# A change to a kernel

A Trainium2 kernel in raw Bass for eight cores. Each change is traced through the code before it is run; then its result is given, and at the end why.

## The inputs

From the reference program:

~~~python
kernel_name = 'mk_prb_d1_jaxref_2048_e792ce'
def setup_inputs(seed: int = 0):
    np.random.seed(seed)
    _w = jnp.asarray
    def _L0_attn_setup():
        import jax, jax.numpy as jnp
        import numpy as np
        BSZ, T, D, N, R = (2, 2048, 2048, 16, 128)
        key = jax.random.key(seed)
        ks = jax.random.split(key, 5)
        x = jax.random.normal(ks[0], (BSZ, T, D), dtype=jnp.float32)
        W_xproj = jax.random.normal(ks[1], (R + 2 * N, D), dtype=jnp.float32) * 0.02
        W_dt = jax.random.normal(ks[2], (D, R), dtype=jnp.float32) * 0.02
        b_dt = jnp.exp(jax.random.uniform(ks[3], (D,), minval=np.log(0.001), maxval=np.log(0.1)).astype(jnp.float32))
        A_log = jax.random.normal(ks[4], (D, N), dtype=jnp.float32) * 0.01
        D_param = jnp.ones((D,), dtype=jnp.float32)
        return {'x': x, 'W_xproj': W_xproj, 'W_dt': W_dt, 'b_dt': b_dt, 'A_log': A_log, 'D_param': D_param}
    _L0_attn_in = _L0_attn_setup()
    def _L0_ffn_setup():
        import jax, jax.numpy as jnp
        import numpy as np
        @jax.custom_vjp
        def ste_sign(x):
            return jnp.sign(x)
        def _ste_fwd(x):
            return (jnp.sign(x), None)
        def _ste_bwd(_, g):
            return (g,)
        ste_sign.defvjp(_ste_fwd, _ste_bwd)
        D_MODEL = 2048
        D_HIDDEN = 8192
        key = jax.random.key(seed)
        k_x, k_up, k_dn = jax.random.split(key, 3)
        x = jax.random.normal(k_x, (2, 2048, D_MODEL), dtype=jnp.float32)
        up_weight = jax.random.normal(k_up, (D_HIDDEN, D_MODEL), dtype=jnp.float32) * 0.02
        down_weight = jax.random.normal(k_dn, (D_MODEL, D_HIDDEN), dtype=jnp.float32) * 0.02
        up_scale = jnp.ones((D_HIDDEN,), dtype=jnp.float32)
        down_scale = jnp.ones((D_MODEL,), dtype=jnp.float32)
        output_scale = jnp.ones((1,), dtype=jnp.float32)
        return {'x': x, 'up_weight': up_weight, 'down_weight': down_weight, 'up_scale': up_scale, 'down_scale': down_scale, 'output_scale': output_scale}
    _L0_ffn_in = _L0_ffn_setup()
    _d = {
        "L0_attn_x": _L0_attn_in["x"],
        "L0_attn_W_xproj": _L0_attn_in["W_xproj"],
        "L0_attn_W_dt": _L0_attn_in["W_dt"],
        "L0_attn_b_dt": _L0_attn_in["b_dt"],
        "L0_attn_A_log": _L0_attn_in["A_log"],
        "L0_attn_D_param": _L0_attn_in["D_param"],
        "L0_ffn_up_weight": _L0_ffn_in["up_weight"],
        "L0_ffn_down_weight": _L0_ffn_in["down_weight"],
        "L0_ffn_up_scale": _L0_ffn_in["up_scale"],
        "L0_ffn_down_scale": _L0_ffn_in["down_scale"],
        "L0_ffn_output_scale": _L0_ffn_in["output_scale"],
    }
    _x0 = _d["L0_attn_x"]
    _d["L0_attn_x"] = jax.random.normal(jax.random.fold_in(jax.random.key(seed), 1), (16, 2048, 2048), dtype=_x0.dtype)
    del _x0
    return _d
~~~

## The kernel

This version passes the check below.

~~~python
import numpy as np
import ml_dtypes
from contextlib import ExitStack
import concourse.bass as bass
import concourse.mybir as mybir
from concourse.bass_utils import run_bass_kernel_spmd
F32 = mybir.dt.float32
BF16 = mybir.dt.bfloat16
AF = mybir.ActivationFunctionType
ALU = mybir.AluOpType
AX = mybir.AxisListType
B_CORE = 2
T = 2048
D = 2048
N = 16
HID = 8192
TT = 512
NT = (B_CORE * T) // TT
SEQ = T // TT
NDC = D // 128
NJ = HID // 128
UPT = NJ + 64
STEPS = NT * NDC
NPOS = STEPS * N
NU = NT * UPT
LA = 3
LB = 4
NWR = 3
NLD = 3
P0 = 6
class Sem:
    def __init__(self, stack, nc, name):
        self.h = stack.enter_context(nc.semaphore(name))
        self.name = name
        self.n = 0
def build_nc():
    nc = bass.Bass("TRN2", target_bir_lowering=False)
    def dram(name, shape, dt, kind):
        return nc.dram_tensor(name, shape, dt, kind=kind).ap()
    x_d = dram("x", [B_CORE * T, D], F32, "ExternalInput")
    wx_d = dram("wx", [128, NDC * 160], F32, "ExternalInput")
    wdt_d = dram("wdt", [128, D], F32, "ExternalInput")
    alog_d = dram("alog", [128, NDC * N], F32, "ExternalInput")
    bdt_d = dram("bdt", [128, NDC], F32, "ExternalInput")
    dpar_d = dram("dpar", [128, NDC], F32, "ExternalInput")
    usc_d = dram("usc", [128, NJ], F32, "ExternalInput")
    dsc_d = dram("dsc", [128, NDC], F32, "ExternalInput")
    osc_d = dram("osc", [128, 1], F32, "ExternalInput")
    w_d = dram("w", [UPT, 128, 2048], F32, "ExternalInput")
    idf_d = dram("identf", [128, 128], F32, "ExternalInput")
    idb_d = dram("identb", [128, 128], BF16, "ExternalInput")
    cv_d = dram("cvals", [128, 3], F32, "ExternalInput")
    out_d = dram("out", [B_CORE * T, D], F32, "ExternalOutput")
    scr_w = dram("scr_w", [UPT, 128, 2048], BF16, "Internal")
    scr_x = dram("scr_x", [NT, NDC, 128, TT], BF16, "Internal")
    scr_bc = dram("scr_bc", [NT, 32 * TT], BF16, "Internal")
    scr_z = dram("scr_z", [B_CORE * T, D], F32, "Internal")
    stk = ExitStack()
    def sb(name, shape, dt):
        return stk.enter_context(nc.sbuf_tensor(name, shape, dt))
    def pst(name, shape, dt):
        return stk.enter_context(nc.psum_tensor(name, shape, dt))
    with stk:
        xn = sb("xn", [128, NDC * TT], BF16)
        bct = sb("bct", [128, 32 * TT], BF16)
        hid = sb("hid", [128, NJ * TT], BF16)
        h_t = sb("h", [128, 4 * TT], F32)
        acc = sb("acc", [128, 2 * 4 * TT], F32)
        Bu = sb("Bu", [128, LB * TT], F32)
        delta = sb("delta", [128, 2 * TT], F32)
        u_t = sb("u", [128, TT], F32)
        xc = sb("xc", [128, 2 * TT], BF16)
        ld = sb("ld", [128, NLD * 1024], F32)
        xnt = sb("xnt", [128, 2 * 512], BF16)
        dx = sb("dx", [128, TT], F32)
        xz = sb("xz", [128, 2 * TT], F32)
        zf = sb("zf", [128, 2 * TT], F32)
        f_t = sb("f", [128, TT], F32)
        wr = sb("wr", [128, NWR * 2048], BF16)
        wx_sb = sb("wx_sb", [128, NDC * 160], BF16)
        wdt_sb = sb("wdt_sb", [128, D], BF16)
        negA = sb("negA", [128, NDC * N], F32)
        st = sb("st", [128, NDC * N], F32)
        dr = sb("dr", [128, 2 * TT], BF16)
        bc = sb("bc", [32, TT], BF16)
        bdt_sb = sb("bdt_sb", [128, NDC], F32)
        dpar_sb = sb("dpar_sb", [128, NDC], F32)
        usc_sb = sb("usc_sb", [128, NJ], F32)
        dsos = sb("dsos", [128, NDC], F32)
        osc_sb = sb("osc_sb", [128, 1], F32)
        cv_sb = sb("cv_sb", [128, 3], F32)
        idf = sb("idf", [128, 128], F32)
        idb = sb("idb", [128, 128], BF16)
        ln = sb("ln", [128, 64], F32)
        ps_dA = pst("ps_dA", [128, LA * 512], F32)
        ps_f = pst("ps_f", [128, 2 * 512], F32)
        ps_m = pst("ps_m", [128, 512], F32)
        ps_z = pst("ps_z", [128, 512], F32)
        ps_o = pst("ps_o", [128, 512], F32)
        ps_tr = ps_m[:, 0:256].bitcast(BF16)
        def sem(name):
            return Sem(stk, nc, name)
        s_cst = sem("s_cst")
        s_pe, s_act, s_dve, s_pool = sem("s_pe"), sem("s_act"), sem("s_dve"), sem("s_pool")
        s_ld = [sem(f"s_ld{i}") for i in range(NLD)]
        s_wr = [sem(f"s_wr{i}") for i in range(NWR)]
        s_ws = [sem(f"s_ws{i}") for i in range(NWR)]
        s_xs, s_bs = sem("s_xs"), sem("s_bs")
        s_xc = [sem("s_xc0"), sem("s_xc1")]
        s_bct = [sem(f"s_bct{i}") for i in range(4)]
        s_xz = [sem("s_xz0"), sem("s_xz1")]
        s_zs = [sem("s_zs0"), sem("s_zs1")]
        s_zf = [sem("s_zf0"), sem("s_zf1")]
        s_os = [sem("s_os0"), sem("s_os1")]
        PE, ACT, DVE, POOL, SP = nc.tensor, nc.scalar, nc.vector, nc.gpsimd, nc.sync
        held = {}
        def need(eng, *tokens):
            for t in tokens:
                if t is None:
                    continue
                s, v = t
                key = (id(eng), s.name)
                if held.get(key, 0) < v:
                    eng.wait_ge(s.h, v)
                    held[key] = v
        def done(instr, s, k=1):
            instr.then_inc(s.h, k)
            s.n += k
            return (s, s.n)
        def dma(to, of, s):
            return done(SP.dma_start(to, of), s, 16)
        tk = {}
        def past(name, i):
            return tk[name, i] if i >= 0 else None
        tk["wx0"] = dma(ld[:, 0:2048], wx_d[:, 0:2048], s_cst)
        dma(ld[:, 2048:2560], wx_d[:, 2048:2560], s_cst)
        dma(negA[:, :], alog_d[:, :], s_cst)
        dma(bdt_sb[:, :], bdt_d[:, :], s_cst)
        dma(dpar_sb[:, :], dpar_d[:, :], s_cst)
        dma(usc_sb[:, :], usc_d[:, :], s_cst)
        dma(dsos[:, :], dsc_d[:, :], s_cst)
        dma(osc_sb[:, :], osc_d[:, :], s_cst)
        dma(cv_sb[:, :], cv_d[:, :], s_cst)
        dma(idf[:, :], idf_d[:, :], s_cst)
        tk["cst"] = dma(idb[:, :], idb_d[:, :], s_cst)
        ACT.add_instruction(mybir.InstLoadActFuncSet(
            name=nc.get_next_instruction_name(), act_func_set_id=6, ins=[], outs=[]))
        need(ACT, tk["cst"])
        tk["wx"] = done(ACT.copy(wx_sb[:, :], ld[:, 0:2560]), s_act)
        need(SP, tk["wx"])
        tk["wdt_ld"] = dma(ld[:, 0:2048], wdt_d[:, :], s_cst)
        t = done(ACT.activation(negA[:, :], negA[:, :], AF.Exp), s_act)
        need(ACT, t)
        done(ACT.mul(negA[:, :], negA[:, :], cv_sb[:, 2:3]), s_act)
        done(ACT.mul(dsos[:, :], dsos[:, :], osc_sb[:, 0:1]), s_act)
        need(ACT, tk["wdt_ld"])
        tk["wdt"] = done(ACT.copy(wdt_sb[:, :], ld[:, 0:2048]), s_act)
        need(ACT, tk["wdt"])
        hooks = {}
        def at(pos, fn):
            hooks.setdefault(pos, []).append(fn)
        jobs = []
        def job(pos, src, use):
            jobs.append((pos, len(jobs), src, use))
        def set_jobs():
            jobs.sort()
            for i, (pos, _, src, use) in enumerate(jobs):
                slot = i % NLD
                buf = ld[:, slot * 1024:(slot + 1) * 1024]
                def load(i=i, slot=slot, buf=buf, src=src):
                    need(SP, tk["ld_free", i - NLD] if i >= NLD else tk["wdt"])
                    tk["ld", i] = dma(buf, src, s_ld[slot])
                def run(i=i, buf=buf, use=use):
                    need(ACT, tk["ld", i])
                    tk["ld_free", i] = use(buf)
                if i < NLD:
                    at(-1000, load)
                else:
                    at(jobs[i - NLD][0], load)
                at(pos, run)
        def plan_ln(k, base):
            def stat(ts, hf):
                def use(buf):
                    c = ts * 2 + hf
                    need(ACT, past("ln_free", k - 1), tk.get("junk"))
                    t = done(ACT.activation(xnt[:, 0:1024], buf, AF.Square,
                                            accum_out=ln[:, c:c + 1]), s_act)
                    need(ACT, t)
                    tk["junk"] = done(ACT.activation(xnt[:, 0:1024], buf, AF.Copy,
                                                     accum_out=ln[:, 8 + c:9 + c]), s_act)
                    return tk["junk"]
                return use
            for i in range(8):
                ts, hf = i // 2, i % 2
                row = k * TT + ts * 128
                job(base + 84 + 6 * i, x_d[row:row + 128, hf * 1024:(hf + 1) * 1024],
                    stat(ts, hf))
            def chain0():
                need(POOL, tk["junk"])
                a = ln[:, 0:16].rearrange("p (c h) -> p c h", h=2)
                tk["ln_sum"] = done(POOL.tensor_tensor(ln[:, 16:24], a[:, :, 0], a[:, :, 1],
                                                       ALU.add), s_pool)
            def chain1():
                need(ACT, tk["ln_sum"])
                done(ACT.mul(ln[:, 24:28], ln[:, 20:24], -1.0 / D), s_act)
                t = done(ACT.mul(ln[:, 28:32], ln[:, 16:20], 1.0 / D), s_act)
                need(ACT, t)
                tk["ln_m2"] = done(ACT.activation(ln[:, 32:36], ln[:, 24:28], AF.Square), s_act)
            def chain2():
                need(POOL, tk["ln_m2"])
                tk["ln_var"] = done(POOL.tensor_tensor(ln[:, 36:40], ln[:, 28:32], ln[:, 32:36],
                                                       ALU.subtract), s_pool)
            def chain3():
                need(ACT, tk["ln_var"])
                t = done(ACT.activation(ln[:, 40:44], ln[:, 36:40], AF.Ln,
                                        bias=cv_sb[:, 0:1]), s_act)
                need(ACT, t)
                tk["ln_rstd"] = done(ACT.activation(ln[:, 44:48], ln[:, 40:44], AF.Exp,
                                                    scale=cv_sb[:, 1:2]), s_act)
            def chain4():
                need(POOL, tk["ln_rstd"])
                tk["ln_nmr"] = done(POOL.tensor_tensor(ln[:, 48:52], ln[:, 24:28], ln[:, 44:48],
                                                       ALU.mult), s_pool)
            for i, fn in enumerate((chain0, chain1, chain2, chain3, chain4)):
                at(base + 130 + 2 * i, fn)
            spots = [base + 144 + 16 * a + b for a in range(6) for b in (7, 11, 15)]
            def norm(j, buf):
                ts, hf = j // 2, j % 2
                for e in range(2):
                    i = 2 * j + e
                    need(ACT, tk["ln_nmr"], tk["junk"], past("xT", 16 * k + i - 2))
                    tk["xnt", k, i] = done(ACT.activation(
                        xnt[:, e * 512:(e + 1) * 512], buf[:, e * 512:(e + 1) * 512],
                        AF.Identity, scale=ln[:, 44 + ts:45 + ts],
                        bias=ln[:, 48 + ts:49 + ts]), s_act)
                tk["ln_free", k] = tk["xnt", k, 2 * j + 1]
                return tk["xnt", k, 2 * j + 1]
            for j in range(8):
                ts, hf = j // 2, j % 2
                row = k * TT + ts * 128
                job(spots[2 * j] - 2, x_d[row:row + 128, hf * 1024:(hf + 1) * 1024],
                    lambda buf, j=j: norm(j, buf))
            def trans(i):
                need(PE, tk["xnt", k, i], tk.get("m_free"), tk["cst"])
                e = i % 2
                for b in range(4):
                    ins = PE.transpose(ps_tr[:, b * 128:(b + 1) * 128],
                                       xnt[:, e * 512 + b * 128:e * 512 + (b + 1) * 128],
                                       idb[:, :])
                tk["xT", 16 * k + i] = done(ins, s_pe)
            def evict(i):
                ts, g = i // 4, i % 4
                need(ACT, tk["xT", 16 * k + i], past("mm", (k - 1) * UPT + 63),
                     past("xs", k - 1), past("xz_mm", k - 1))
                to = xn[:, :].rearrange("p (c t) -> p c t", c=NDC)[
                    :, g * 4:(g + 1) * 4, ts * 128:(ts + 1) * 128]
                tk["m_free"] = tk["xT_ev", k] = done(
                    ACT.copy(to, ps_tr[:, 0:512].rearrange("p (a b) -> p a b", a=4)), s_act)
            for i in range(16):
                at(spots[i], lambda i=i: trans(i))
                at(spots[i] + 2, lambda i=i: evict(i))
            def xstore():
                need(SP, tk["xT_ev", k])
                tk["xs", k] = dma(scr_x[k].rearrange("c p t -> p c t"),
                                  xn[:, :].rearrange("p (c t) -> p c t", c=NDC), s_xs)
            def proj(lo, hi, to):
                need(PE, tk["xT_ev", k], tk["wx"], tk.get("m_free"))
                for c in range(NDC):
                    ins = PE.matmul(to, wx_sb[:, c * 160 + lo:c * 160 + hi],
                                    xn[:, c * TT:(c + 1) * TT],
                                    start=(c == 0), stop=(c == NDC - 1))
                tk["xz_mm", k] = done(ins, s_pe)
            def get_dr():
                need(ACT, tk["xz_mm", k], past("dmm", 16 * (k - 1) - 1))
                tk["m_free"] = tk["dr", k] = done(
                    ACT.copy(dr[:, (k % 2) * TT:(k % 2 + 1) * TT], ps_m[:, :]), s_act)
            def get_bc():
                need(ACT, tk["xz_mm", k], past("bs", k - 1))
                tk["m_free"] = tk["bc", k] = done(ACT.copy(bc[:, :], ps_m[0:32, :]), s_act)
            def bstore():
                need(SP, tk["bc", k])
                tk["bs", k] = dma(scr_bc[k].rearrange("(r t) -> r t", r=32), bc[:, :], s_bs)
            p = spots[15]
            at(p + 3, xstore)
            at(p + 3, lambda: proj(128, 160, ps_m[0:32, :]))
            at(p + 5, get_bc)
            at(p + 6, bstore)
            at(p + 7, lambda: proj(0, 128, ps_m[:, :]))
            at(p + 9, get_dr)
        def load_bct(k, i):
            if k > 0:
                last = 16 * (16 * k - 1) + (i % 2) * 8 + 7
                need(SP, tk["Bu", last] if i < 2 else tk["w", last])
            need(SP, tk["bs", k])
            tk["bct", k, i] = dma(bct[:, i * 4096:(i + 1) * 4096],
                                  scr_bc[k, i * 4096:(i + 1) * 4096].partition_broadcast(128),
                                  s_bct[i])
        def load_xc(s):
            k, c = divmod(s, NDC)
            need(SP, tk["xs", k], past("dx", s - 2), past("u", s - 2))
            tk["xc", s] = dma(xc[:, (s % 2) * TT:(s % 2 + 1) * TT], scr_x[k, c], s_xc[s % 2])
        def delta_mm(s):
            k, c = divmod(s, NDC)
            need(PE, tk["dr", k], tk["wdt"], tk.get("m_free"))
            tk["dmm", s] = done(PE.matmul(ps_m[:, :], wdt_sb[:, c * 128:(c + 1) * 128],
                                          dr[:, (k % 2) * TT:(k % 2 + 1) * TT],
                                          start=True, stop=True), s_pe)
        def dslot(s):
            return delta[:, (s % 2) * TT:(s % 2 + 1) * TT]
        def softplus(s):
            c = s % NDC
            need(ACT, tk["dmm", s], past("u", s - 2))
            tk["m_free"] = done(ACT.activation(dslot(s), ps_m[:, :], AF.Exp,
                                               bias=bdt_sb[:, c:c + 1]), s_act)
            need(ACT, tk["m_free"])
            tk["delta", s] = done(ACT.activation(dslot(s), dslot(s), AF.Ln, bias=1.0), s_act)
        def get_u(s):
            need(POOL, tk["delta", s], tk["xc", s], past("Bu", N * s - 1))
            tk["u", s] = done(POOL.tensor_tensor(u_t[:, :], dslot(s),
                                                 xc[:, (s % 2) * TT:(s % 2 + 1) * TT],
                                                 ALU.mult), s_pool)
        def get_dx(s):
            c = s % NDC
            need(ACT, tk["xc", s], past("zT", s - 1))
            tk["dx", s] = done(ACT.activation(dx[:, :], xc[:, (s % 2) * TT:(s % 2 + 1) * TT],
                                              AF.Identity, scale=dpar_sb[:, c:c + 1]), s_act)
        def get_dA(g):
            s, n = divmod(g, N)
            col = (s % NDC) * N + n
            need(ACT, tk["delta", s], past("scan", g - LA))
            b = g % LA
            tk["dA", g] = done(ACT.activation(ps_dA[:, b * 512:(b + 1) * 512], dslot(s), AF.Exp,
                                              scale=negA[:, col:col + 1]), s_act)
        def get_Bu(g):
            s, n = divmod(g, N)
            k = s // NDC
            need(POOL, tk["u", s], tk["bct", k, n // 8], past("scan", g - LB))
            b = g % LB
            tk["Bu", g] = done(POOL.tensor_tensor(Bu[:, b * TT:(b + 1) * TT], u_t[:, :],
                                                  bct[:, n * TT:(n + 1) * TT], ALU.mult), s_pool)
        def scan(g):
            s, n = divmod(g, N)
            k, c = divmod(s, NDC)
            col = c * N + n
            need(DVE, tk["dA", g], tk["Bu", g], past("w", g - 4))
            first = 0.0
            if k % SEQ:
                need(DVE, tk["st", g - N * NDC])
                first = st[:, col:col + 1]
            a, b, i = g % LA, g % LB, n % 4
            tk["scan", g] = done(DVE.tensor_tensor_scan(
                h_t[:, i * TT:(i + 1) * TT], ps_dA[:, a * 512:(a + 1) * 512],
                Bu[:, b * TT:(b + 1) * TT], first, ALU.mult, ALU.add), s_dve)
        def after_four(g):
            s, n = divmod(g, N)
            k, c = divmod(s, NDC)
            q = n // 4
            ac = acc[:, (s % 2) * 2048:(s % 2 + 1) * 2048]
            need(DVE, tk["scan", g])
            if k % SEQ != SEQ - 1:
                t = done(DVE.tensor_copy(
                    st[:, c * N + 4 * q:c * N + 4 * q + 4],
                    h_t[:, :].rearrange("p (n t) -> p n t", n=4)[:, :, TT - 1]), s_dve)
                for i in range(4):
                    tk["st", g - 3 + i] = t
                need(DVE, t)
            need(DVE, tk["bct", k, 2 + q // 2], past("zT", s - 2))
            C = bct[:, (16 + 4 * q) * TT:(20 + 4 * q) * TT]
            t = done(DVE.tensor_tensor(ac if q == 0 else h_t[:, :], h_t[:, :], C, ALU.mult),
                     s_dve)
            if q:
                need(DVE, t)
                t = done(DVE.tensor_tensor(ac, ac, h_t[:, :], ALU.add), s_dve)
            for i in range(4):
                tk["w", g - 3 + i] = t
            tk["acc", s] = t
        def load_xz(s):
            k, c = divmod(s, NDC)
            need(SP, past("zs", s - 2))
            tk["xz", s] = dma(
                xz[:, (s % 2) * TT:(s % 2 + 1) * TT].rearrange("p (b c) -> p b c", b=4),
                x_d[k * TT:(k + 1) * TT, c * 128:(c + 1) * 128].rearrange(
                    "(b p) c -> p b c", p=128), s_xz[s % 2])
        def z_trans(s):
            need(PE, tk["acc", s], tk["dx", s], past("z_add", s - 1), tk["cst"])
            ac = acc[:, (s % 2) * 2048:(s % 2 + 1) * 2048]
            src = [dx[:, :]] + [ac[:, i * TT:(i + 1) * TT] for i in range(4)]
            for i, a in enumerate(src):
                for b in range(4):
                    ins = PE.matmul(ps_z[:, b * 128:(b + 1) * 128], a[:, b * 128:(b + 1) * 128],
                                    idf[:, :], start=(i == 0 and b == 0), stop=(i == 4),
                                    is_transpose=True, skip_group_check=True)
            tk["zT", s] = done(ins, s_pe)
        def z_add(s):
            need(DVE, tk["zT", s], tk["xz", s])
            sl = xz[:, (s % 2) * TT:(s % 2 + 1) * TT]
            tk["z_add", s] = done(DVE.tensor_tensor(sl, sl, ps_z[:, :], ALU.add), s_dve)
        def z_store(s):
            k, c = divmod(s, NDC)
            need(SP, tk["z_add", s])
            tk["zs", s] = dma(
                scr_z[k * TT:(k + 1) * TT, c * 128:(c + 1) * 128].rearrange(
                    "(b p) c -> p b c", p=128),
                xz[:, (s % 2) * TT:(s % 2 + 1) * TT].rearrange("p (b c) -> p b c", b=4),
                s_zs[s % 2])
        def unit_pos(m):
            return P0 + 2 * m
        def wslot(m):
            return wr[:, (m % NWR) * 2048:(m % NWR + 1) * 2048]
        def sign_half(m, hf):
            def use(buf):
                need(ACT, past("mm", m - NWR), past("ws", m - NWR))
                tk["sg", m, hf] = done(
                    ACT.sign(wslot(m)[:, hf * 1024:(hf + 1) * 1024], buf), s_act)
                return tk["sg", m, hf]
            return use
        def w_store(m):
            need(SP, tk["sg", m, 0], tk["sg", m, 1])
            tk["ws", m] = dma(scr_w[m], wslot(m), s_ws[m % NWR])
        def w_load(m):
            need(SP, tk["mm", m - NWR], tk["ws", m % UPT])
            if m - NWR < UPT:
                need(SP, tk["ws", m - NWR])
            tk["wl", m] = dma(wslot(m), scr_w[m % UPT], s_wr[m % NWR])
        bank = {"n": 0}
        def unit(m):
            k, j = divmod(m, UPT)
            if k == 0:
                need(PE, tk["sg", m, 0], tk["sg", m, 1])
            else:
                need(PE, tk["wl", m])
            W = wslot(m)
            up = j < NJ
            q = (j - NJ) % 4
            if up or q == 0:
                need(PE, past("ps_free", bank["n"] - 2))
                tk["bank", m] = bank["n"] % 2
                tk["use", m] = bank["n"]
                bank["n"] += 1
            else:
                tk["bank", m] = tk["bank", m - 1]
                tk["use", m] = tk["use", m - 1]
            b = tk["bank", m]
            if up:
                need(PE, tk["xT_ev", k])
            else:
                need(PE, tk["relu", k * UPT + 16 * q + 15])
            for i in range(16):
                rhs = xn if up else hid
                o = (i if up else 16 * q + i) * TT
                ins = PE.matmul(ps_f[:, b * 512:(b + 1) * 512], W[:, i * 128:(i + 1) * 128],
                                rhs[:, o:o + TT], start=(i == 0 and (up or q == 0)),
                                stop=(i == 15 and (up or q == 3)))
            tk["mm", m] = done(ins, s_pe)
        def relu(m):
            j = m % UPT
            b = tk["bank", m]
            need(ACT, tk["mm", m])
            tk["relu", m] = tk["ps_free", tk["use", m]] = done(
                ACT.activation(hid[:, j * TT:(j + 1) * TT], ps_f[:, b * 512:(b + 1) * 512],
                               AF.Relu, scale=usc_sb[:, j:j + 1]), s_act)
        def f_get(m, s):
            c = s % NDC
            b = tk["bank", m]
            need(ACT, tk["mm", m], past("fT", s - 1))
            tk["f", s] = tk["ps_free", tk["use", m]] = done(
                ACT.activation(f_t[:, :], ps_f[:, b * 512:(b + 1) * 512], AF.Identity,
                               scale=dsos[:, c:c + 1]), s_act)
        def f_trans(s):
            need(PE, tk["f", s], past("o_add", s - 1))
            for b in range(4):
                ins = PE.matmul(ps_o[:, b * 128:(b + 1) * 128], f_t[:, b * 128:(b + 1) * 128],
                                idf[:, :], start=True, stop=True, is_transpose=True)
            tk["fT", s] = done(ins, s_pe)
        def load_zf(s):
            k, c = divmod(s, NDC)
            need(SP, tk["zs", s], past("os", s - 2))
            tk["zf", s] = dma(
                zf[:, (s % 2) * TT:(s % 2 + 1) * TT].rearrange("p (b c) -> p b c", b=4),
                scr_z[k * TT:(k + 1) * TT, c * 128:(c + 1) * 128].rearrange(
                    "(b p) c -> p b c", p=128), s_zf[s % 2])
        def o_add(s):
            need(DVE, tk["fT", s], tk["zf", s])
            sl = zf[:, (s % 2) * TT:(s % 2 + 1) * TT]
            tk["o_add", s] = done(DVE.tensor_tensor(sl, sl, ps_o[:, :], ALU.add), s_dve)
        def o_store(s):
            k, c = divmod(s, NDC)
            need(SP, tk["o_add", s])
            tk["os", s] = dma(
                out_d[k * TT:(k + 1) * TT, c * 128:(c + 1) * 128].rearrange(
                    "(b p) c -> p b c", p=128),
                zf[:, (s % 2) * TT:(s % 2 + 1) * TT].rearrange("p (b c) -> p b c", b=4),
                s_os[s % 2])
        for k in range(NT):
            plan_ln(k, 256 * (k - 1))
        for m in range(UPT):
            for hf in range(2):
                job(unit_pos(m) - 1, w_d[m, :, hf * 1024:(hf + 1) * 1024], sign_half(m, hf))
        set_jobs()
        for i in range(4):
            at(-15, lambda i=i: load_bct(0, i))
        for k in range(1, NT):
            e = 256 * k
            at(e - 9 - LB + 0.6, lambda k=k: load_bct(k, 0))
            at(e - 9 + 0.6, lambda k=k: load_bct(k, 2))
            at(e - 1 - LB + 0.6, lambda k=k: load_bct(k, 1))
            at(e - 1 + 0.6, lambda k=k: load_bct(k, 3))
        for s in range(STEPS):
            p = 16 * s
            at(p - 20, lambda s=s: load_xc(s))
            at(p - 14, lambda s=s: delta_mm(s))
            at(p - 11 + 0.5, lambda s=s: softplus(s))
            at(p - LB, lambda s=s: get_u(s))
            at(p + 6.5, lambda s=s: get_dx(s))
            at(p + 10, lambda s=s: load_xz(s))
            at(p + 18, lambda s=s: z_trans(s))
            at(p + 24, lambda s=s: z_add(s))
            at(p + 26, lambda s=s: z_store(s))
        for m in range(NU):
            p = unit_pos(m)
            k, j = divmod(m, UPT)
            if k == 0:
                at(p, lambda m=m: w_store(m))
            else:
                at(p - 2 * NWR + 1, lambda m=m: w_load(m))
            at(p, lambda m=m: unit(m))
            if j < NJ:
                at(p + 3.5, lambda m=m: relu(m))
            elif (j - NJ) % 4 == 3:
                s = k * NDC + (j - NJ) // 4
                at(p + 3.5, lambda m=m, s=s: f_get(m, s))
                at(p + 5, lambda s=s: f_trans(s))
                at(p + 7, lambda s=s: load_zf(s))
                at(p + 12, lambda s=s: o_add(s))
                at(p + 14, lambda s=s: o_store(s))
        for g in range(NPOS):
            at(g + 0.1, lambda g=g: scan(g))
            at(g - LA + 0.2, lambda g=g: get_dA(g))
            at(g - LB + 0.3, lambda g=g: get_Bu(g))
            if g % 4 == 3:
                at(g + 0.4, lambda g=g: after_four(g))
        for p in sorted(hooks):
            for fn in hooks[p]:
                fn()
        for s in s_os:
            SP.wait_ge(s.h, s.n)
    return nc
def _pack_inputs(W_xproj, W_dt, b_dt, A_log, D_param, up_w, dn_w, us, ds, osf):
    f32 = np.float32
    wx = np.ascontiguousarray(
        np.asarray(W_xproj, f32).T.reshape(16, 128, 160)
        .transpose(1, 0, 2).reshape(128, 16 * 160))
    wdt = np.ascontiguousarray(np.asarray(W_dt, f32).T)
    alog = np.ascontiguousarray(
        np.asarray(A_log, f32).reshape(16, 128, 16)
        .transpose(1, 0, 2).reshape(128, 256))
    bdt = np.ascontiguousarray(np.asarray(b_dt, f32).reshape(16, 128).T)
    dpar = np.ascontiguousarray(np.asarray(D_param, f32).reshape(16, 128).T)
    usc = np.ascontiguousarray(np.asarray(us, f32).reshape(64, 128).T)
    dsc = np.ascontiguousarray(np.asarray(ds, f32).reshape(16, 128).T)
    osc = np.ascontiguousarray(
        np.broadcast_to(np.asarray(osf, f32).reshape(1, 1), (128, 1)))
    upw = (np.asarray(up_w, f32).reshape(64, 128, 16, 128)
           .transpose(0, 3, 2, 1).reshape(64, 128, 2048))
    dnw = (np.asarray(dn_w, f32).reshape(16, 128, 4, 16, 128)
           .transpose(0, 2, 4, 3, 1).reshape(64, 128, 2048))
    w = np.ascontiguousarray(np.concatenate([upw, dnw], axis=0))
    identf = np.eye(128, dtype=f32)
    identb = np.eye(128, dtype=ml_dtypes.bfloat16)
    cvals = np.ascontiguousarray(
        np.broadcast_to(np.array([[1e-5, -0.5, -1.0]], f32), (128, 3)))
    return dict(wx=wx, wdt=wdt, alog=alog, bdt=bdt, dpar=dpar, usc=usc,
                dsc=dsc, osc=osc, w=w, identf=identf, identb=identb, cvals=cvals)
def kernel(L0_attn_x, L0_attn_W_xproj, L0_attn_W_dt, L0_attn_b_dt,
           L0_attn_A_log, L0_attn_D_param, L0_ffn_up_weight,
           L0_ffn_down_weight, L0_ffn_up_scale, L0_ffn_down_scale,
           L0_ffn_output_scale):
    shared = _pack_inputs(L0_attn_W_xproj, L0_attn_W_dt, L0_attn_b_dt,
                          L0_attn_A_log, L0_attn_D_param, L0_ffn_up_weight,
                          L0_ffn_down_weight, L0_ffn_up_scale,
                          L0_ffn_down_scale, L0_ffn_output_scale)
    x = np.asarray(L0_attn_x, np.float32)
    nc = build_nc()
    in_maps = []
    for c in range(8):
        im = dict(shared)
        im["x"] = np.ascontiguousarray(x[2 * c:2 * c + 2].reshape(B_CORE * T, D))
        in_maps.append(im)
    res = run_bass_kernel_spmd(nc, in_maps, core_ids=list(range(8)))
    out = np.stack([np.asarray(r["out"], np.float32).reshape(B_CORE, T, D)
                    for r in res.results], axis=0)
    return np.ascontiguousarray(out.reshape(16, T, D))
~~~

## The check

Each version is built for the chip and then run in the instruction-level simulator with its race detector on. The run must end, and the outputs must be finite and agree with the reference within bounds. A version can fail by a data race, a semaphore race, a deadlock, NaN or inf, wrong values, a read of memory that it has not written, or a refusal by the build. The simulator fills memory that was never written with NaN and refuses most reads of bytes that still belong to an earlier tile. The race detector takes semaphore waits and drains, with what follows from them, as order. Queue order serves between TensorE's matmuls and transposes, except in the row-tile case below; on another engine it does not order a compute instruction's write after an earlier compute instruction's read, whatever the distance. It also counts as data races, when nothing orders them, two engines on one PSUM bank and 32-partition quadrant, reads included; two matmuls from different row tiles of one tiling mode into one bank and quadrant; and two Pool instructions in which different Q7 cores both read or both write the same 16 partitions, the cores being counted from each operand's start partition. A wait on an engine's compute instruction covers its earlier compute instructions. Most reads of SBUF or PSUM bytes last written under another tensor's name are refused, padding included.

## Change 1, to the kernel above

~~~diff
--- before.py
+++ after.py
@@ -23,7 +23,7 @@
 STEPS = NT * NDC
 NPOS = STEPS * N
 NU = NT * UPT
-LA = 3
+LA = 4
 LB = 4
 NWR = 3
 NLD = 3
@@ -64,7 +64,7 @@
         xn = sb("xn", [128, NDC * TT], BF16)
         bct = sb("bct", [128, 32 * TT], BF16)
         hid = sb("hid", [128, NJ * TT], BF16)
-        h_t = sb("h", [128, 4 * TT], F32)
+        w_t = sb("w_t", [128, 4 * TT], F32)
         acc = sb("acc", [128, 2 * 4 * TT], F32)
         Bu = sb("Bu", [128, LB * TT], F32)
         delta = sb("delta", [128, 2 * TT], F32)
@@ -92,11 +92,10 @@
         idf = sb("idf", [128, 128], F32)
         idb = sb("idb", [128, 128], BF16)
         ln = sb("ln", [128, 64], F32)
-        ps_dA = pst("ps_dA", [128, LA * 512], F32)
+        ps_h = pst("ps_h", [128, LA * 512], F32)
         ps_f = pst("ps_f", [128, 2 * 512], F32)
         ps_m = pst("ps_m", [128, 512], F32)
         ps_z = pst("ps_z", [128, 512], F32)
-        ps_o = pst("ps_o", [128, 512], F32)
         ps_tr = ps_m[:, 0:256].bitcast(BF16)
         def sem(name):
             return Sem(stk, nc, name)
@@ -327,9 +326,9 @@
         def get_dA(g):
             s, n = divmod(g, N)
             col = (s % NDC) * N + n
-            need(ACT, tk["delta", s], past("scan", g - LA))
+            need(ACT, tk["delta", s], past("w", g - LA), past("st", g - LA))
             b = g % LA
-            tk["dA", g] = done(ACT.activation(ps_dA[:, b * 512:(b + 1) * 512], dslot(s), AF.Exp,
+            tk["dA", g] = done(ACT.activation(ps_h[:, b * 512:(b + 1) * 512], dslot(s), AF.Exp,
                                               scale=negA[:, col:col + 1]), s_act)
         def get_Bu(g):
             s, n = divmod(g, N)
@@ -342,38 +341,44 @@
             s, n = divmod(g, N)
             k, c = divmod(s, NDC)
             col = c * N + n
-            need(DVE, tk["dA", g], tk["Bu", g], past("w", g - 4))
+            need(DVE, tk["dA", g], tk["Bu", g])
             first = 0.0
             if k % SEQ:
                 need(DVE, tk["st", g - N * NDC])
                 first = st[:, col:col + 1]
-            a, b, i = g % LA, g % LB, n % 4
+            a, b = g % LA, g % LB
+            h = ps_h[:, a * 512:(a + 1) * 512]
             tk["scan", g] = done(DVE.tensor_tensor_scan(
-                h_t[:, i * TT:(i + 1) * TT], ps_dA[:, a * 512:(a + 1) * 512],
-                Bu[:, b * TT:(b + 1) * TT], first, ALU.mult, ALU.add), s_dve)
+                h, h, Bu[:, b * TT:(b + 1) * TT], first, ALU.mult, ALU.add), s_dve)
+        def carry(g):
+            s, n = divmod(g, N)
+            k, c = divmod(s, NDC)
+            tk["st", g] = tk["st", g - 1] = None
+            if k % SEQ != SEQ - 1:
+                a = (g - 1) % LA
+                need(ACT, tk["scan", g])
+                tk["st", g] = tk["st", g - 1] = done(ACT.copy(
+                    st[:, c * N + n - 1:c * N + n + 1],
+                    ps_h[:, a * 512:(a + 2) * 512].rearrange("p (n t) -> p n t", n=2)[
+                        :, :, TT - 1]), s_act)
+        def after_two(g):
+            s, n = divmod(g, N)
+            k, c = divmod(s, NDC)
+            a = (g - 1) % LA
+            ac = acc[:, (s % 2) * 2048:(s % 2 + 1) * 2048]
+            to = ac if n < 4 else w_t
+            o = (n - 1) % 4 * TT
+            need(DVE, tk["scan", g], tk["bct", k, 2 + n // 8],
+                 past("zT", s - 2) if n < 4 else tk["acc", s])
+            tk["w", g] = tk["w", g - 1] = tk["acc", s] = done(DVE.tensor_tensor(
+                to[:, o:o + 2 * TT], ps_h[:, a * 512:(a + 2) * 512],
+                bct[:, (15 + n) * TT:(17 + n) * TT], ALU.mult), s_dve)
         def after_four(g):
             s, n = divmod(g, N)
-            k, c = divmod(s, NDC)
-            q = n // 4
             ac = acc[:, (s % 2) * 2048:(s % 2 + 1) * 2048]
-            need(DVE, tk["scan", g])
-            if k % SEQ != SEQ - 1:
-                t = done(DVE.tensor_copy(
-                    st[:, c * N + 4 * q:c * N + 4 * q + 4],
-                    h_t[:, :].rearrange("p (n t) -> p n t", n=4)[:, :, TT - 1]), s_dve)
-                for i in range(4):
-                    tk["st", g - 3 + i] = t
-                need(DVE, t)
-            need(DVE, tk["bct", k, 2 + q // 2], past("zT", s - 2))
-            C = bct[:, (16 + 4 * q) * TT:(20 + 4 * q) * TT]
-            t = done(DVE.tensor_tensor(ac if q == 0 else h_t[:, :], h_t[:, :], C, ALU.mult),
-                     s_dve)
-            if q:
-                need(DVE, t)
-                t = done(DVE.tensor_tensor(ac, ac, h_t[:, :], ALU.add), s_dve)
-            for i in range(4):
-                tk["w", g - 3 + i] = t
-            tk["acc", s] = t
+            if n > 4:
+                need(DVE, tk["w", g])
+                tk["acc", s] = done(DVE.tensor_tensor(ac, ac, w_t[:, :], ALU.add), s_dve)
         def load_xz(s):
             k, c = divmod(s, NDC)
             need(SP, past("zs", s - 2))
@@ -382,7 +387,7 @@
                 x_d[k * TT:(k + 1) * TT, c * 128:(c + 1) * 128].rearrange(
                     "(b p) c -> p b c", p=128), s_xz[s % 2])
         def z_trans(s):
-            need(PE, tk["acc", s], tk["dx", s], past("z_add", s - 1), tk["cst"])
+            need(PE, tk["acc", s], tk["dx", s], tk.get("z_free"), tk["cst"])
             ac = acc[:, (s % 2) * 2048:(s % 2 + 1) * 2048]
             src = [dx[:, :]] + [ac[:, i * TT:(i + 1) * TT] for i in range(4)]
             for i, a in enumerate(src):
@@ -394,7 +399,8 @@
         def z_add(s):
             need(DVE, tk["zT", s], tk["xz", s])
             sl = xz[:, (s % 2) * TT:(s % 2 + 1) * TT]
-            tk["z_add", s] = done(DVE.tensor_tensor(sl, sl, ps_z[:, :], ALU.add), s_dve)
+            tk["z_add", s] = tk["z_free"] = done(
+                DVE.tensor_tensor(sl, sl, ps_z[:, :], ALU.add), s_dve)
         def z_store(s):
             k, c = divmod(s, NDC)
             need(SP, tk["z_add", s])
@@ -467,9 +473,9 @@
                 ACT.activation(f_t[:, :], ps_f[:, b * 512:(b + 1) * 512], AF.Identity,
                                scale=dsos[:, c:c + 1]), s_act)
         def f_trans(s):
-            need(PE, tk["f", s], past("o_add", s - 1))
+            need(PE, tk["f", s], tk.get("z_free"))
             for b in range(4):
-                ins = PE.matmul(ps_o[:, b * 128:(b + 1) * 128], f_t[:, b * 128:(b + 1) * 128],
+                ins = PE.matmul(ps_z[:, b * 128:(b + 1) * 128], f_t[:, b * 128:(b + 1) * 128],
                                 idf[:, :], start=True, stop=True, is_transpose=True)
             tk["fT", s] = done(ins, s_pe)
         def load_zf(s):
@@ -482,7 +488,8 @@
         def o_add(s):
             need(DVE, tk["fT", s], tk["zf", s])
             sl = zf[:, (s % 2) * TT:(s % 2 + 1) * TT]
-            tk["o_add", s] = done(DVE.tensor_tensor(sl, sl, ps_o[:, :], ALU.add), s_dve)
+            tk["o_add", s] = tk["z_free"] = done(
+                DVE.tensor_tensor(sl, sl, ps_z[:, :], ALU.add), s_dve)
         def o_store(s):
             k, c = divmod(s, NDC)
             need(SP, tk["o_add", s])
@@ -514,8 +521,8 @@
             at(p + 6.5, lambda s=s: get_dx(s))
             at(p + 10, lambda s=s: load_xz(s))
             at(p + 18, lambda s=s: z_trans(s))
-            at(p + 24, lambda s=s: z_add(s))
-            at(p + 26, lambda s=s: z_store(s))
+            at(p + 20.5, lambda s=s: z_add(s))
+            at(p + 22, lambda s=s: z_store(s))
         for m in range(NU):
             p = unit_pos(m)
             k, j = divmod(m, UPT)
@@ -529,16 +536,20 @@
             elif (j - NJ) % 4 == 3:
                 s = k * NDC + (j - NJ) // 4
                 at(p + 3.5, lambda m=m, s=s: f_get(m, s))
-                at(p + 5, lambda s=s: f_trans(s))
+                at(p + 10, lambda s=s: f_trans(s))
                 at(p + 7, lambda s=s: load_zf(s))
-                at(p + 12, lambda s=s: o_add(s))
+                at(p + 12.5, lambda s=s: o_add(s))
                 at(p + 14, lambda s=s: o_store(s))
         for g in range(NPOS):
             at(g + 0.1, lambda g=g: scan(g))
-            at(g - LA + 0.2, lambda g=g: get_dA(g))
             at(g - LB + 0.3, lambda g=g: get_Bu(g))
+            if g % 2:
+                at(g + 0.2, lambda g=g: carry(g))
+                at(g + 0.4, lambda g=g: after_two(g))
+                at(g - LA + 0.6, lambda g=g: get_dA(g - 1))
+                at(g - LA + 0.6, lambda g=g: get_dA(g))
             if g % 4 == 3:
-                at(g + 0.4, lambda g=g: after_four(g))
+                at(g + 0.5, lambda g=g: after_four(g))
         for p in sorted(hooks):
             for fn in hooks[p]:
                 fn()
~~~

### Trace

1. Hunks in order.
- `LA` 3 to 4: the size and ring index of the dA banks.
- `h_t` is replaced by `w_t`, same shape [128, 2048] F32.
- `ps_dA` becomes `ps_h`, 4 banks; `ps_o` is removed.
- `get_dA` writes `ps_h` bank `g % 4` and waits on `w` and `st` of g-4.
- `scan` runs in place on `ps_h` and loses its wait on `w`.
- New `carry` (ACT) copies the last columns of two `ps_h` banks into `st`, token on `s_act`.
- New `after_two` (DVE) multiplies two `ps_h` banks by `bct` into `acc` or `w_t`.
- `after_four` keeps only `ac += w_t`.
- `z_trans`, `z_add`, `f_trans`, `o_add` share `ps_z` through token `z_free`.
- Positions: `z_add` p+20.5, `z_store` p+22, `f_trans` p+10, `o_add` p+12.5; `carry`, `after_two` and paired `get_dA` on odd g.

2. Space. PSUM: `ps_h` 4 + `ps_f` 2 + `ps_m` 1 + `ps_z` 1 = 8 banks, all there are. SBUF: `w_t` takes the 8192 bytes per partition that `h_t` gave up.

3. Token lookups at build time. `get_dA(g-1)` and `get_dA(g)` sit at g-4+0.6 and look up `w` and `st` of g-5 and g-4. For g=1 and g=3 both are negative and `past` gives None. For g=5, position 1.6, the keys are 0 and 1, set by `carry(1)` at 1.2 and `after_two(1)` at 1.4. `get_dA(0)` is at -2.4, after `softplus(0)` at -10.5. For step s the first `get_dA` is at 16s-2.4, after `softplus(s)` at 16s-10.5. `load_bct(k, 2)` at e-8.4 needs `tk["w", e-9]`, set at e-8.6; `load_bct(k, 3)` at e-0.4 needs `tk["w", e-1]`, set at e-0.6. `tk["acc", s]` for n=5 was set at n=1. Every key exists, and every wait points at an instruction emitted earlier, so no cycle of waits forms.

4. Operands. The scan has one PSUM tensor input (`h`), one SBUF input (`Bu`), an fp32 PSUM output. `after_two` has one PSUM input over two banks and the bf16 `bct` slice. `carry` reads PSUM with a step of 512 along the partition and writes `st` fp32 on ACT, an engine with PSUM access. Whether the builder takes a scan with output equal to its first input, the Trainium skill does not say; nothing printed decides it.

5. Values. For g=1: a=0, banks 0 and 1 hold n=0,1; `bct[:, 16*TT:18*TT]` is C rows 0,1; o=0, into `ac`. For g=3: banks 2,3, C rows 2,3, o=2·TT. For g=5: banks 0,1, `w_t[:, 0:2*TT]`, C rows 4,5. `after_four(7)` adds all of `w_t`, fully written by g=5 and g=7. For n=15: `bct[:, 30*TT:32*TT]`, in bounds; `tk["bct", k, 3]` holds those rows. `carry(1)` writes `st[:, 0:2]` from column 511 of banks 0,1. The arithmetic matches the earlier form.

6. Reuse of a `ps_h` bank by `get_dA`. Is bank 0 overwritten while still read? `get_dA(4)` has `need(ACT, tk["delta", s], past("w", g - LA), past("st", g - LA))`: `w` 0 is `after_two(1)` on `s_dve`, `st` 0 is `carry(1)` on `s_act`. Both readers are awaited, and `after_two(1)` covers the scans before it. Closed by that line.

7. `w_t` and `acc`. `after_two(9)` overwrites `w_t[:, 0:1024]`, read by `after_four(7)`; it waits on `tk["acc", s]`, which at 9.4 is that add. For n=5 of step s+1 the token is `after_two` of n=3, later on DVE than the last add of step s, hence covering it. `after_four` waits on `tk["w", g]`. For n<4 the write to `ac` waits on `past("zT", s - 2)`. These hold.

8. `carry` against `after_two`. Both run for the same odd g, and both read `ps_h[:, a * 512:(a + 2) * 512]` on all 128 partitions. Does anything order them? Take g=1, k=0, where `0 % 4 != 3` so the copy is emitted.
- 1.1: `scan(1)` on DVE, token (`s_dve`, 2), being the second DVE instruction.
- 1.2: `carry(1)`: `need(ACT, tk["scan", g])`, ACT waits `s_dve >= 2`, then reads column 511 of banks 0 and 1.
- 1.4: `after_two(1)`: `need(DVE, tk["scan", g], tk["bct", k, 2 + n // 8], past("zT", s - 2) if n < 4 else tk["acc", s])`. That is `s_dve >= 2`, `s_bct2 >= 16`, and None.
The latest `s_act` value DVE holds comes from `scan(1)` waiting on `tk["dA", 1]`, emitted at -2.4, before `carry(1)`. The other tokens it holds, `Bu` 1 (emitted at -2.7) and the `bct` DMA (at -15), also predate the copy. In the other direction `carry(1)` does not wait on `after_two(1)`; the first ACT wait on it is in `get_dA(4)`, after the copy. The removed block ran its `tensor_copy` on DVE with `need(DVE, t)`; the new code has no wait on `tk["st", g]` in `after_two`. So an ACT read and a DVE read of banks 0 and 1, all four quadrants, are released by the same semaphore value with no order between them. The Trainium skill, "PSUM — Partial Sum Buffer", states that ScalarE and VectorE on one bank and quadrant collide even when both only read, and the check counts this as a data race.

9. Middle and last trips of the same pair. g=515 (k=2, n=3): banks 2,3; `after_two` waits on the scan, `bct` and `zT` of step 30, none of which follows `carry(515)`. The same gap. For k=3 and k=7 no copy is emitted, so g=2047 is free of it; six of eight tiles carry it.

10. `st`. `scan(g)` for k%4≠0 waits on `tk["st", g - 256]`, now on `s_act`. The overwrite by `carry(g)` follows `tk["scan", g]`, which covers the reads by scans g-1 and g. In order.

11. Shared `ps_z`. `z_trans(s)` is at 16s+18, that is 2 mod 16, and `z_add` at 4.5 mod 16. The `f_trans` units have m ≡ 3 mod 4, p = 6+2m ≡ 12 or 4 mod 16, so `f_trans` at p+10 is 6 or 14 mod 16 and `o_add` at 8.5 or 0.5. First case: m=67, p=140, `f_trans` 150, `o_add` 152.5; `z_add(8)` is at 148.5, `z_trans(9)` at 162. The intervals 2–4.5, 6–8.5, 14–16.5 do not overlap, and each writer waits on `tk.get("z_free")`, the last reader. `f_get` for the next s at p+11.5 finds `fT` set at p+10 and waits on it. `load_zf(127)` at m=1023, position 2059, finds `zs` 127 set at 2054. This sharing is ordered.

12. Weighing. Space, lookups, values and the `ps_z` sharing close. The in-place scan is undecided but no printed line refuses it. The unordered ACT and DVE reads of one PSUM bank pair in step 8 are present on every schedule and first arise at g=1. The forecast is a data race, a PSUM bank conflict between `carry(1)` and `after_two(1)`.

Verdict before the run: it fails with a data race (chance of passing: 3 in 100).

### Result

The version failed with a data race.

~~~text
PsumBankConflict: PSUM bank conflict (core 0): DVE READ(ps_h) and the earlier Activation READ(ps_h) both use PSUM bank 0, partitions 0-31, and nothing orders them: the earlier instruction is Activation instruction #67 and engine DVE is only synchronized with Activation instructions through #64.
Prior Instruction I-381 : ACT TensorCopy out=[dt.float32@st_set:[[256, 128], [1, 2]]] in=[dt.float32@ps_h_set+511:[[2048, 128], [512, 2]]]  update:S[s_act]++1
Current Instruction I-386 : DVE TensorTensor out=[dt.float32@acc_set:[[4096, 128], [1, 1024]]] in=[dt.float32@ps_h_set:[[2048, 128], [1, 1024]], dt.bfloat16@bct_set+8192:[[16384, 128], [1, 1024]]] op=AluOpType.mult  update:S[s_dve]++1
~~~

## Trying a fix

Step 8 found this fault: I-381 is `carry(1)`, I-386 is `after_two(1)`, both reading bank 0. DVE is synchronized with Activation through #64, while the copy is #67. `after_two` must wait on `tk["st", g]`, which `carry` sets first; no other bank has this slip.

~~~diff
--- before.py
+++ after.py
@@ -369,5 +369,5 @@
             to = ac if n < 4 else w_t
             o = (n - 1) % 4 * TT
-            need(DVE, tk["scan", g], tk["bct", k, 2 + n // 8],
+            need(DVE, tk["scan", g], tk["st", g], tk["bct", k, 2 + n // 8],
                  past("zT", s - 2) if n < 4 else tk["acc", s])
             tk["w", g] = tk["w", g - 1] = tk["acc", s] = done(DVE.tensor_tensor(
~~~

`carry` is emitted at g+0.2 and waits only on `scan(g)`, so the new wait at g+0.4 has an earlier producer and closes no cycle. Where `carry` copies nothing the token is None, which `need` skips. ACT then finishes reading the bank pair before DVE multiplies it. Banks and bytes are unchanged. The remaining risk is a fault hidden behind the first, in the in-place scan or the shared `ps_z`; the orders there recount cleanly. Chance of passing: 88 in 100.

The patched version passed the check.

The patched version passed; it was not run on a chip. The patch cures the fault: the DVE multiply now waits for the ACT copy, giving up their overlap in the six tiles that copy. The cause's "no other bank has this slip" is false as to `ps_h`: step 8 shows bank 1, and step 9 shows banks 2 and 3, unordered as well. The one patched line orders every such pair, so no other place needs mending.

## Why change 1 failed

The deciding rule is the check's: two engines on one PSUM bank and quadrant need an order between them, reads included. The Trainium skill, "PSUM — Partial Sum Buffer", agrees. The earlier kernel made this copy on DVE from SBUF `h_t`, and its multiply waited for the copy by `need(DVE, t)`. A chip can be harmed when the two reads meet on one bank and quadrant at the same time: that page reports status 1004 and mostly wrong data for colliding readers (not run for this kernel).

The trace in hindsight. Step 8 decided it, and its finding that DVE's latest ACT token is `dA` 1 agrees with the message: `get_dA(2)` and `get_dA(3)`, at -0.4, are the two ACT instructions between #64 and the copy, #67. The doubt in step 4 is settled for the builder and the simulator: the in-place `tensor_tensor_scan` builds, and the patched version keeps it and passes; its behaviour on a chip is not run. The patched version also keeps the shared `ps_z` of step 11 and the `w_t` waits of step 7 unchanged.

To carry over. When a change moves a buffer into PSUM or hands one of its readers to another engine, list every read and write of each bank and 32-partition quadrant, and check that any two on different engines are ordered by waits, directly or through other instructions, two reads included. A shared wait on the producer releases both at once.
